# A change to a kernel

A Trainium2 kernel in raw Bass. Each change is traced through the code before it is run; then its result is given, and at the end why.

## The inputs

From the reference program:

~~~python
kernel_name = 'mk_hybrid_d1_jaxref_r4_e774d6'
~~~

The reference program's inputs, by name, type and shape:

~~~text
L0_attn_a_x: float32 [8, 2048, 256]
L0_attn_a_in_proj_w: float32 [512, 256]
L0_attn_a_sel_proj_w: float32 [2072, 256]
L0_attn_a_out_proj_w: float32 [256, 512]
L0_attn_a_A_log: float32 [8]
L0_attn_a_dt_bias: float32 [8]
L0_attn_a_rms_weight: float32 [512]
L0_attn_b_in_w: float32 [256, 768]
L0_attn_b_in_b: float32 [768]
L0_attn_b_short_w: float32 [768, 3]
L0_attn_b_short_b: float32 [768]
L0_attn_b_mlp_w1: float32 [3, 64]
L0_attn_b_mlp_b1: float32 [64]
L0_attn_b_mlp_w2: float32 [64, 64]
L0_attn_b_mlp_b2: float32 [64]
L0_attn_b_mlp_w3: float32 [64, 64]
L0_attn_b_mlp_b3: float32 [64]
L0_attn_b_mlp_wo: float32 [64, 256]
L0_attn_b_freq: float32 [1, 64]
L0_attn_b_filt_bias: float32 [256]
L0_attn_b_out_w: float32 [256, 256]
L0_attn_b_out_b: float32 [256]
L0_ffn_W_r: float32 [256, 256]
L0_ffn_W_k: float32 [256, 256]
L0_ffn_W_v: float32 [256, 256]
L0_ffn_mu_r: float32 [256]
L0_ffn_mu_k: float32 [256]
~~~

## The kernel

This version passes the check below. Parts that the changes do not touch are left out, as marked.

~~~python
import numpy as np
import concourse.bass as bass
from concourse import mybir
from collections import namedtuple
from contextlib import ExitStack
F32 = mybir.dt.float32
F32R = mybir.dt.float32r
ALU = mybir.AluOpType
ACT = mybir.ActivationFunctionType
BATCH, SEQ, DIM = 8, 2048, 256
HEADS, HEAD_U, STATE = 8, 64, 128
TOK = 128
CHUNKS = SEQ // TOK
TILES = BATCH * CHUNKS
COLS = TILES * HEADS
KT = DIM // 128
GROUP = 4
INNER = 3 * DIM
FILT = 64
LN_EPS, RMS_EPS = 1e-5, 1e-6
P_COS, P_SIN, P_A, P_G, P_RHO, P_W, P_EL, P_ET, P_ALL = 0, 8, 24, 40, 48, 56, 64, 72, 80
P_EARLY = P_G
BEYOND, TINY = 1e38, 1e-30
ROUND = 12582912.0
TWO_PI_HI = 6.28125
TWO_PI_LO = float(2.0 * np.pi - 6.28125)
SIN_LIMIT = 3.1415925
def wait(eng, sem, value):
    if isinstance(value, int) and value <= 0:
        return
    eng.wait_ge(sem, value)
def over(ap, n):
    return ap.unsqueeze(len(ap.shape)).broadcast_to(list(ap.shape) + [n])
def normalise_tokens(nc, ctx, t):
    sb = lambda name, shape, dt=F32: ctx.enter_context(nc.sbuf_tensor(name, shape, dt))
    ps = lambda name, shape, dt=F32: ctx.enter_context(nc.psum_tensor(name, shape, dt))
# ... lines 37 to 40 left out
    two = lambda name, shape: [sb(f"{name}{p}", shape) for p in range(2)]
    xn, stats, mean_var = two("xn_g", [128, 4, DIM]), two("stats_g", [128, 4, 6]), two("mean_var_g", [128, 4, 2])
    var_eps, rstd, xt = two("var_eps_g", [128, 4]), two("rstd_g", [128, 4]), two("xt_g", [128, 4, KT, TOK])
    p_tr = [[ps(f"p_tr{p}{k}", [128, 4 * TOK]) for k in range(KT)] for p in range(2)]
    p_scT, scT = [ps(f"p_scT{p}", [128, TOK]) for p in range(2)], two("scT_g", [128, TOK])
# ... lines 46 to 66 left out
    with nc.Block() as block:
# ... lines 68 to 77 left out
        def _(pool):
            g_ = nc.gpsimd
            g_.memset(t["ident"][:, :], 0.0)
# ... lines 81 to 88 left out
            g_.affine_select(out=t["ident"][:, :], in_=t["ident"][:, :], compare_op=ALU.not_equal, fill=1.0,
# ... lines 90 to 99 left out
            g_.tensor_tensor(t["bound"][:, :], t["upto"][:, :], t["ident"][:, :], ALU.subtract)
# ... lines 101 to 103 left out
            g_.tensor_tensor(t["bound"][:, :], t["bound"][:, :], t["ident"][:, :], ALU.add)
# ... lines 105 to 141 left out
        def _(pe):
            pe.wait_ge(consts, 2)
            pe.wait_ge(w_in, 16)
            def transpose(n, g, v):
# ... lines 146 to 148 left out
                for k in range(KT):
                    for q in range(4):
                        last = nc.tensor.transpose(p_tr[p][k][:, q * TOK:(q + 1) * TOK],
                                                   xn[p][:, q, k * 128:(k + 1) * 128], t["ident"][:, :])
# ... lines 153 to 162 left out
            def scalars_over(n, g, v):
# ... lines 164 to 166 left out
                nc.tensor.transpose(p_sc[p][:, :, :].rearrange("p q n -> p (q n)"), scT[p][:, :], t["ident"][:, :]).then_inc(scal_ready, 1)
# ... lines 168 to 173 left out
        def _(act):
            def copy_and_store(n, g, v):
# ... lines 176 to 179 left out
                for k in range(KT):
                    last = nc.scalar.copy(xt[p][:, :, k, :], p_tr[p][k][:, :].rearrange("p (q t) -> p q t", q=4))
# ... lines 182 to 185 left out
            def take_rows(n, g, v):
# ... lines 187 to 189 left out
                nc.scalar.copy(scT[p][:, :], p_scT[p][:, :]).then_inc(rows_taken, 1)
# ... lines 191 to 196 left out
def scan_and_filter(nc, ctx, t):
    sb = lambda name, shape, dt=F32: ctx.enter_context(nc.sbuf_tensor(name, shape, dt))
    sem = lambda name: ctx.enter_context(nc.semaphore(name))
    HALF = SEQ // 2
    params = sb("params_all", [128, TILES, P_ALL])
# ... lines 202 to 205 left out
    omd = sb("sp_omd", [128, COLS + HEADS])
    dt_bias, a_neg = sb("dt_bias", [128, HEADS]), sb("a_neg", [128, HEADS])
    el_rows = arr["dth"][:, :].rearrange("p (b n) -> p b n", b=BATCH)
    params_flat = params[:, :, :].rearrange("p t n -> p (t n)")
# ... lines 210 to 217 left out
    pp = [ctx.enter_context(nc.psum_tensor(f"p_sp{k}", [128, COLS], F32)) for k in range(3)]
# ... lines 219 to 224 left out
    as3 = lambda ap: ap.rearrange("p (t h) -> p t h", h=HEADS)
    col = lambda at: params[:, :, at:at + HEADS]
# ... lines 227 to 229 left out
    with nc.Block() as block:
        @block.sync
        def _(sp):
# ... lines 233 to 237 left out
            for half in range(2):
                rows = slice(half * FILT, (half + 1) * FILT)
                for dst, src in ((w2, "mlp_w2"), (w3, "mlp_w3"), (wo, "mlp_wo"), (freq_b, "freq_b")):
                    sp.dma_start(dst[rows, :], t[src]).then_inc(s["small_in"], 16)
# ... lines 242 to 250 left out
            sp.dma_start(t["params_dram"], params[:, :, :]).then_inc(s["stored"], 16)
# ... lines 252 to 285 left out
        def _(dve):
# ... lines 287 to 305 left out
            v_.tensor_tensor(as3(arr["dt"][:, :]), scal[:, :, 0:8],
                             dt_bias[:, :].unsqueeze(1).broadcast_to([128, TILES, HEADS]), ALU.add)
            v_.memset(omd[:, COLS:COLS + HEADS], 0.0)
# ... lines 309 to 319 left out
            v_.tensor_tensor(as3(arr["dth"][:, :]), as3(arr["dt"][:, :]), scal[:, :, 16:24], ALU.mult)
            v_.tensor_tensor(as3(arr["a"][:, :]), as3(arr["dt"][:, :]),
                             a_neg[:, :].unsqueeze(1).broadcast_to([128, TILES, HEADS]), ALU.mult)
# ... lines 323 to 361 left out
            v_.tensor_copy(col(P_A), as3(a_hi[:, :].bitcast(F32)))
            v_.tensor_tensor(col(P_A + HEADS), as3(arr["a"][:, :]), as3(a_hi[:, :].bitcast(F32)), ALU.subtract)
            v_.tensor_scalar(arr["e2"][:, :], arr["e1"][:, :], 1e-30, None, ALU.max)
            v_.tensor_copy(col(P_G), as3(arr["e1"][:, :]))
# ... lines 366 to 368 left out
            v_.scalar_tensor_tensor(out=col(P_RHO), in0=as3(arr["gam"][:, :]), scalar=TINY, in1=as3(arr["e1"][:, :]), op0=ALU.max, op1=ALU.mult)
            dve.wait_ge(s["scan_act"], SINES)
            pair = params[:, :, P_SIN:P_SIN + 16].rearrange("p t (h s) -> p t h s", s=2)
            v_.tensor_copy(col(P_COS), as3(arr["dt"][:, :]))
            v_.tensor_copy(pair[:, :, :, 1], as3(off))
            v_.tensor_scalar(pair[:, :, :, 0], as3(off), -1.0, None, ALU.mult)
            dve.wait_ge(s["scan_act"], EXPS)
            by_seq = params[:, :, :].rearrange("p (b c) n -> p b c n", b=BATCH)
            v_.memset(by_seq[:, :, 0, P_EL:P_ALL], 0.0)
            v_.memset(el_rows[0:HEADS, :, :], 0.0)
# ... lines 379 to 381 left out
            for n, (bank, k, half) in enumerate(outs):
                dve.wait_ge(s["layer_out"], 4 + n)
                c = slice(TOK - 1 + half * HALF, TOK - 1 + (half + 1) * HALF)
# ... lines 385 to 387 left out
        def _(act):
            s_ = nc.scalar
            act.wait_ge(s["scan_dve"], DT)
            act.wait_ge(s["small_in"], 16 * 12)
            s_.activation(arr["e1"][:, :], arr["m"][:, :], ACT.Exp, scale=-1.0)
            s_.activation(as3(arr["e2"][:, :]), t["scal"][:, :, 8:16], ACT.Exp, scale=-1.0)
            s_.activation(a_neg[:, :], a_neg[:, :], ACT.Exp)
            act.drain()
            s_.activation(arr["e1"][:, :], arr["e1"][:, :], ACT.Ln, bias=1.0)
            act.drain().then_inc(s["scan_act"], 1)
            act.wait_ge(s["reduced"], 1)
            s_.activation(h[:, :], r[:, :], ACT.Sin).then_inc(s["sine"], 1)
            act.wait_ge(s["weights_in"], 16 * 11)
            for raw, (hi, lo) in ((raw_bc, w_bc), (raw_u, w_u), (raw_in, in_w)):
                s_.copy(hi[:, :, :], raw).then_inc(s["weights_hi"], 1)
            act.wait_ge(s["reduced"], 2)
            s_.activation(h[:, :], r[:, :], ACT.Sin).then_inc(s["sine"], 1)
            act.wait_ge(s["scan_pe"], SUMS)
# ... lines 406 to 412 stand in the diff
            act.wait_ge(s["scan_dve"], TURNED)
            s_.activation(off, turn, ACT.Sin)
            s_.activation(arr["dt"][:, :], arr["m"][:, :], ACT.Sin)
            act.drain().then_inc(s["scan_act"], 1)
            act.wait_ge(s["reduced"], 3)
            s_.activation(h[:, :], r[:, :], ACT.Sin).then_inc(s["sine"], 1)
        @block.tensor
        def _(pe):
            mm = nc.tensor.matmul
            def filter_layer(layer):
                w, src = LAYERS[layer]
                wait(pe, s["sine"], layer)
                for half in range(2):
                    rows = slice(half * FILT, (half + 1) * FILT)
                    for q in range(2):
                        c = slice(q * 512, (q + 1) * 512)
                        if layer == 0:
                            last = mm(ph[rows, c], w[:, :], src[:, half * HALF + q * 512:half * HALF + (q + 1) * 512], start=True, stop=True)
                        else:
                            last = mm(ph[rows, c], w[rows, :], src[rows, c], start=True, stop=True)
# ... lines 433 to 437 left out
            for q in range(2):
                c = slice(q * 512, (q + 1) * 512)
                mm(pp[0][:, c], t["upto"][:, :], arr["dth"][:, c], start=True, stop=True)
                mm(pp[1][:, c], t["ones"][:, :], arr["dth"][:, c], start=True, stop=True)
            pe.wait_ge(s["scan_dve"], OMD)
            for q in range(2):
                c, c1 = slice(q * 512, (q + 1) * 512), slice(q * 512 + HEADS, (q + 1) * 512 + HEADS)
                mm(pp[2][:, c], t["nxt"][:, :], omd[:, c], start=True, stop=False)
                last = mm(pp[2][:, c], t["wrap"][:, :], omd[:, c1], start=False, stop=True)
# ... lines 447 to 449 left out
            for q in range(2):
                c = slice(q * 512, (q + 1) * 512)
                mm(pp[0][:, c], t["upto"][:, :], arr["a"][:, c], start=True, stop=True)
                mm(pp[1][:, c], t["after"][:, :], arr["a"][:, c], start=True, stop=True)
                last = mm(pp[2][:, c], t["ones"][:, :], arr["a"][:, c], start=True, stop=True)
            last.then_inc(s["scan_pe"], 1)
            pe.wait_ge(s["scan_act"], EL)
            for b in range(BATCH):
                last = mm(pp[0][:, b * TOK:(b + 1) * TOK], arr["a"][:, b * 128:(b + 1) * 128], t["upto"][:, :], start=True, stop=True)
# ... lines 459 to 461 left out
            for bank, k, half in outs:
                rows = slice(half * FILT, (half + 1) * FILT)
                for q in range(2):
                    c = slice(q * 512, (q + 1) * 512)
                    last = mm(bank[:, c], wo[rows, k * 128:(k + 1) * 128], h[rows, c], start=True, stop=True)
                last.then_inc(s["layer_out"], 1)
def mixer_and_first_ffn(nc, ctx, t):
    sb = lambda name, shape, dt=F32: ctx.enter_context(nc.sbuf_tensor(name, shape, dt))
    W4 = GROUP * STATE
    H64 = GROUP * HEAD_U
    QUAD = 4
    QUADS = TILES // QUAD
    SPAN = QUAD * TOK
    ident, upto, after, bound = t["ident"], t["upto"], t["after"], t["bound"]
    w_u, w_bc, in_w, after_r = t["w_u_sb"], t["w_bc_sb"], t["in_w_sb"], t["after_r"]
    w_out, in_b, short, all_taps_b = t["w_out_sb"], t["in_b_sb"], t["short_sb"], t["all_taps_b_sb"]
    w_r, w_k, w_v, mu, mu_rest = t["w_r_sb"], t["w_k_sb"], t["w_v_sb"], t["mu_sb"], t["mu_rest_sb"]
    keep, rms_eps = t["keep_sb"], t["rms_eps_sb"]
    two = lambda name, shape, dt=F32: [sb(f"{name}{p}", shape, dt) for p in range(2)]
    xnT_raw = two("xnT_raw", [128, KT, TOK])
    xnT = [two(f"xnT{p}", [128, KT, TOK], F32R) for p in range(2)]
    par = two("par", [128, QUAD, P_ALL])
    rot1, rot2 = two("rot1_", [128, W4]), two("rot2_", [128, W4])
    turned_b, turned_c = [two(f"turned_b{g}", [128, W4]) for g in range(2)], two("turned_c", [128, W4])
# ... lines 486 to 492 stand in the diff
    xn = {n: sb(f"xn_{n}", [128, QUAD, DIM]) for n in (1, 2)}
    minus_one = sb("minus_one", [128, 2])
    stats, mean_var, var_eps, rstd, minus_mean, shift = ({n: sb(f"{what}_{n}", [128] + shape) for n in (1, 2)} for what, shape in (
        ("stats", [QUAD, 6]), ("mean_var", [QUAD, 2]), ("var_eps", [QUAD]), ("rstd", [QUAD]), ("minus_mean", [QUAD]), ("shift", [QUAD])))
    x_rk, x_last, x_before = sb("x_rk", [128, 2, KT, SPAN]), sb("x_last", [128, KT]), sb("x_before", [128, KT])
    k_sq, gate = sb("k_sq", [128, KT, SPAN]), sb("gate", [128, QUAD, DIM])
    x2T = two("x2T", [128, KT, SPAN], F32R)
    conv, vx = sb("conv", [128, 6, SPAN]), sb("vx", [128, KT, SPAN])
    up_last, up_kept, up_before, halo, halo_more = (sb(n, [128, 6, 2]) for n in ("up_last", "up_kept", "up_before", "halo", "halo_more"))
    bank = [ctx.enter_context(nc.psum_tensor(f"bank{k}", [128, 512], F32)) for k in range(8)]
# ... lines 503 to 509 stand in the diff
    BY_GROUP = set(names[:19])
    s = {n: ctx.enter_context(nc.semaphore(n)) for n in names}
    PER_QUAD = dict.fromkeys(("store_x2", "store_x0", "store_vx", "first_column", "halo", "short_filter"), 1)
    PER_QUAD |= dict.fromkeys(("rstd1", "norm1", "xn_over", "shifted", "mixed", "key", "relu", "key_sq", "receptance", "tanh", "value", "gated",
                               "residual2", "rstd2", "norm2", "x2n_over", "x2_hi", "x2_lo", "load_xnT0", "load_xnT1", "load_el0", "load_el1"), 2)
    PER_QUAD |= dict.fromkeys(BY_GROUP, 2 * QUAD)
    PER_QUAD |= dict.fromkeys(("widen", "took", "taps"), 6)
    def wait_for(eng, step, i):
        if step[:-1] in BY_GROUP:
            step, i = step[:-1], 2 * i + int(step[-1])
        each = 16 if step.startswith(("load", "store")) else 1
# ... lines 521 to 527 stand in the diff
    Y_BANK, OUT_BANK, W_BANK = (1, 0, 1, 1), (1, 0, 1, 1), (1, 0, 1, 1, 0, 1)
    y_use, out_use = [(f"sum_over{q}", "mean_sq", 4, q - 2) for q in range(4)], [(f"project_out{q}", "residual1", 4, q - 2) for q in range(4)]
    w_use = [(f"widen{e}", "taps", 6, e - 12) for e in range(6)]
    x2n_use, xn_use = [(f"x2n{k}", "x2_lo", 2, k - 4) for k in range(2)], [(f"xn{k}", "mixed", 2, k - 2) for k in range(2)]
    key_use, r_use, v_use = ([(f"{what}{h}", by, 2, h - 2) for h in range(2)] for what, by in (("key", "relu"), ("receptance", "tanh"), ("value", "gated")))
    BANK_POST = ((x2n_use[0], y_use[1], w_use[1], out_use[1], w_use[4], xn_use[0], key_use[0], r_use[1], v_use[1]),
                 (y_use[0], out_use[0], x2n_use[1], w_use[0], w_use[2], w_use[3], w_use[5], y_use[2], xn_use[1], out_use[2], key_use[1], r_use[0], y_use[3], v_use[0], out_use[3]))
    def bank_read(eng, uses, key, n):
        at = [name for name, _, _, _ in uses].index(key)
        if isinstance(n, int):
            for m, (_, reader, each, off) in enumerate(uses):
                wait_for(eng, reader, each * (n - (0 if m < at else 1)) + off)
        else:
            _, reader, each, off = uses[at - 1]
            wait_for(eng, reader, each * n + (off - (0 if at else each)))
    BC = "bc"
    heads = lambda ap: ap.rearrange("p (h n) -> p h n", h=GROUP)
    all_heads = lambda ap: ap.rearrange("p (h n) -> p h n", h=HEADS)
    turned = lambda w, g, c: turned_c[g] if c else turned_b[g][w.q % 2]
    param = lambda at, w: par[w.p][:, w.q, at:at + HEADS]
    of_group = lambda at, w, g: par[w.p][:, w.q, at + g * GROUP:at + (g + 1) * GROUP]
# ... lines 549 to 552 left out
            def tile(q, lag, step, *args):
                i = QUAD * n + q - lag
                if 0 <= i < TILES:
                    step(i, Place(i // QUAD, i % QUAD, i // QUAD % 2), *args)
# ... lines 557 to 560 left out
    with nc.Block() as block:
        @block.sync
        def _(sp):
# ... lines 564 to 569 left out
            BLOCK = QUAD * TOK * DIM
            rows = lambda name, off: flat[name][bass.ds(off, BLOCK)].rearrange("(q p c) -> p q c", q=QUAD, p=TOK)
            def load_xnT(i, w):
                block_at, freed = at(i * (TOK * DIM)), at(i - 2)
                wait_for(sp, "split_rest", freed)
                sp.dma_start(xnT_raw[w.q % 2][:, :, :], flat["xnT_dram"][bass.ds(block_at, TOK * DIM)]
                             .rearrange("(p k n) -> p k n", p=128, k=KT)).then_inc(s[f"load_xnT{w.q % 2}"], 16)
            def load_el(i, w):
                rows_at, freed = at(i * (HEADS * TOK)), at(2 * i - 2)
                wait(sp, s["take_y"], freed)
                src = el_rows[bass.ds(rows_at, HEADS * TOK)]
# ... lines 581 to 583 left out
            def load_par(n, pp):
                par_at, freed = at(n * (QUAD * P_ALL)), at(n * QUAD - QUAD)
                taken = at(n * (2 * QUAD) - 2 * QUAD)
                wait(sp, s["carry_state"], freed)
                wait(sp, s["take_y"], taken)
                sp.dma_start(par[pp][:, :, :], flat["params_dram"][:, bass.ds(par_at, QUAD * P_ALL)]
                             .rearrange("p (q n) -> p q n", q=QUAD)).then_inc(s[f"load_par{pp}"], 16)
            def load_x(n, pp):
# ... lines 592 to 594 left out
                sp.dma_start(x[pp][:, :, :], rows("x", block_at)).then_inc(s[f"load_x{pp}"], 16)
            def store_x2(n, pp):
                block_at, last = at(n * BLOCK), at(2 * n + 1)
                wait_for(sp, "residual2", last)
                sp.dma_start(rows("x2_dram", block_at), x[pp][:, :, :]).then_inc(s["store_x2"], 16)
# ... lines 600 to 621 left out
        def _(pe):
            mm, tp = nc.tensor.matmul, nc.tensor.transpose
            pe.wait_ge(s["setup"], 1)
            def project_bc(i, w, g, c):
                wait_for(pe, "split_rest", i)
                wait_for(pe, f"rotate_{BC[c]}{1 - g}", i - 1 + g)
                for n, (p, q, k) in enumerate(SPLIT):
                    last = mm(p_bc[c][:, :], xnT[w.q % 2][p][:, k, :], w_bc[q][:, k, c * 1024 + g * W4:c * 1024 + (g + 1) * W4],
                              start=(n == 0), stop=(n == len(SPLIT) - 1))
                last.then_inc(s[f"project_{BC[c]}"], 1)
            def decay_logs(i, w, g):
                wait_for(pe, f"steps{g}", i)
                bank_read(pe, BANK_ARG, f"logs{g}", i)
                mm(p_arg[:, :], after_r[:, :], steps[0][:, :], start=True, stop=False)
                mm(p_arg[:, :], after_r[:, :], steps[1][:, :], start=False, stop=True).then_inc(s["logs"], 1)
            def project_u(i, w):
                wait_for(pe, "split_rest", i)
                bank_read(pe, BANK_GRAM, "values", i)
                for n, (p, q, k) in enumerate(SPLIT):
                    last = mm(p_gram[:, :], xnT[w.q % 2][p][:, k, :], w_u[q][:, k, :], start=(n == 0), stop=(n == len(SPLIT) - 1))
                last.then_inc(s["values"], 1)
            def turn_over(i, w, g, c):
                wait_for(pe, f"turn_{BC[c]}{g}", i)
                bank_read(pe, BANK_TR, f"over_{BC[c]}{g}", i + g)
                for h in range(GROUP):
                    last = tp(p_tr[:, h * TOK:(h + 1) * TOK], turned(w, g, c)[:, h * STATE:(h + 1) * STATE], ident[:, :])
                last.then_inc(s[f"over_{BC[c]}"], 1)
            def gram(i, w, g):
                wait_for(pe, f"copy_b{g}", i)
                wait_for(pe, f"copy_c{g}", i)
                bank_read(pe, BANK_GRAM, f"gram{g}", i + 1)
                for h in range(GROUP):
                    c = slice(h * TOK, (h + 1) * TOK)
                    last = mm(p_gram[:, c], turned_t[g][0][:, c], turned_t[g][1][:, c], start=True, stop=True)
# ... lines 656 to 662 stand in the diff
                    for from_state in range(2):
                        for e in range(2):
                            h = 2 * pair + e
                            v, r = slice((g * GROUP + h) * HEAD_U, (g * GROUP + h + 1) * HEAD_U), slice(h * TOK, (h + 1) * TOK)
                            if from_state:
                                last = mm(p_y[e * 64:(e + 1) * 64, H64 + pair * TOK:H64 + (pair + 1) * TOK], state[w.q % 2][:, v], turned_t[g][1][:, r],
                                          start=True, stop=True)
                            else:
                                mm(p_y[e * 64:(e + 1) * 64, to], u_g[:, v], mix[g][:, r], start=True, stop=True)
                last.then_inc(s["outputs"], 1)
            def new_state(i, w):
# ... lines 674 to 683 stand in the diff
                mm(p_post[Y_BANK[q]][:, 0:1], y_sum[:, :], t["ones"][:, 0:1], start=True, stop=True).then_inc(s["sum_over"], 1)
            def project_out(j, w, n, q):
                wait_for(pe, "take_y1", j)
                bank_read(pe, BANK_POST[OUT_BANK[q]], f"project_out{q}", n)
                for k in range(4):
                    last = mm(p_post[OUT_BANK[q]][:, 0:DIM], yT[w.q % 2][:, k * TOK:(k + 1) * TOK], w_out[:, k, :], start=(k == 0), stop=(k == 3))
                last.then_inc(s["project_out"], 1)
            def xn_over(n, pp):
                wait_for(pe, "norm1", 2 * n + 1)
                for k in range(KT):
                    bank_read(pe, BANK_POST[k], f"xn{k}", n + 1)
                    for q in range(QUAD):
                        last = tp(p_post[k][:, q * TOK:(q + 1) * TOK], xn[1][:, q, k * 128:(k + 1) * 128], ident[:, :])
                    last.then_inc(s["xn_over"], 1)
            def key(n, pp, e):
                wait_for(pe, "mixed", 2 * n + 1)
                bank_read(pe, BANK_POST[e], f"key{e}", n + 1)
                for k in range(KT):
                    last = mm(p_post[e][:, :], w_k[:, k, e * 128:(e + 1) * 128], x_rk[:, 1, k, :], start=(k == 0), stop=(k == KT - 1))
                last.then_inc(s["key"], 1)
            def receptance(n, pp, h):
                bank_read(pe, BANK_POST[1 - h], f"receptance{h}", n + 1)
                for q in range(2):
                    for k in range(KT):
                        last = mm(p_post[1 - h][:, q * DIM:(q + 1) * DIM], x_rk[:, 0, k, (2 * h + q) * TOK:(2 * h + q + 1) * TOK], w_r[:, k, :],
                                  start=(k == 0), stop=(k == KT - 1))
                last.then_inc(s["receptance"], 1)
            def value(n, pp, h):
                wait_for(pe, "key_sq", 2 * n + 1)
                bank_read(pe, BANK_POST[1 - h], f"value{h}", n + 1)
                for q in range(2):
                    for e in range(KT):
                        last = mm(p_post[1 - h][:, q * DIM:(q + 1) * DIM], k_sq[:, e, (2 * h + q) * TOK:(2 * h + q + 1) * TOK], w_v[:, e, :],
                                  start=(e == 0), stop=(e == KT - 1))
                last.then_inc(s["value"], 1)
            def x2n_over(n, pp):
                wait_for(pe, "norm2", 2 * n + 1)
                for k in range(KT):
                    bank_read(pe, BANK_POST[k], f"x2n{k}", n + 2)
                    for q in range(QUAD):
                        last = tp(p_post[k][:, q * TOK:(q + 1) * TOK], xn[2][:, q, k * 128:(k + 1) * 128], ident[:, :])
                    last.then_inc(s["x2n_over"], 1)
            def widen(n, pp, e):
                wait_for(pe, "x2_lo", 2 * n + 1)
                bank_read(pe, BANK_POST[W_BANK[e]], f"widen{e}", n + 2)
                for m, (p, q, k) in enumerate(SPLIT):
                    last = mm(p_post[W_BANK[e]][:, :], in_w[q][:, k, e * 128:(e + 1) * 128], x2T[p][:, k, :],
                              start=(m == 0), stop=(m == len(SPLIT) - 1))
                last.then_inc(s["widen"], 1)
            def body(tile, quad, n):
                for q in range(QUAD):
# ... lines 735 to 742 left out
                    tile(q, 2, sum_over, n, q)
# ... lines 744 to 760 left out
                        quad(1, value, 1)
                    tile(q, 1, new_state)
                    tile(q, 0, turn_over, 0, 1)
                    tile(q, 2, project_out, n, q)
                    if q == 1:
                        quad(2, widen, 3)
                    if q == 2:
                        quad(1, key, 0)
# ... lines 769 to 774 stand in the diff
                        quad(1, key, 1)
                    tile(q, 0, decay_logs, 1)
                    if q == 0:
                        quad(2, x2n_over)
                    if q == 1:
                        quad(2, widen, 5)
            rounds(body)
        @block.scalar
        def _(act):
            s_ = nc.scalar
            def split_xnT(i, w):
                wait_for(act, f"load_xnT{w.q % 2}", 2 * w.n + w.q // 2)
                for user in ("project_b1", "project_c1", "values"):
                    wait_for(act, user, i - 2)
                s_.copy(xnT[w.q % 2][0][:, :, :], xnT_raw[w.q % 2][:, :, :]).then_inc(s["split_hi"], 1)
            def exponentials(i, w, g):
                wait_for(act, f"logs{g}", i)
                wait_for(act, f"mix{g}", i - 1)
                s_.activation(decay[g][:, :], p_arg[:, :], ACT.Exp).then_inc(s["exp"], 1)
            def own_bounds(i, w, g):
                wait_loaded(act, "load_par", w)
                wait_for(act, f"own{g}", i - 1)
                for h in range(GROUP):
                    last = s_.activation(own[g][:, h * TOK:(h + 1) * TOK], bound[:, :], ACT.Identity,
                                         scale=par[w.p][:, w.q, P_RHO + g * GROUP + h:P_RHO + g * GROUP + h + 1])
                last.then_inc(s["diagonal"], 1)
            def copy_turned(i, w, g, c):
                wait_for(act, f"over_{BC[c]}{g}", i)
                wait_for(act, f"gram{g}", i - 1)
# ... lines 804 to 809 stand in the diff
                s_.activation(y_sq[:, :], yT[w.q % 2][:, :], ACT.Square, scale=float((HEADS * HEAD_U) ** -0.5)).then_inc(s["square_y"], 1)
            def mean_square(j, w, q):
                wait_for(act, "sum_over", j)
                wait_for(act, "scan_rstd", j - 1)
                s_.activation(ms_eps[:, :], p_post[Y_BANK[q]][:, 0:1], ACT.Identity, bias=rms_eps[:, :]).then_inc(s["mean_sq"], 1)
            def normalised(n, pp, which, half):
                wait_for(act, f"rstd{which}", 2 * n + half)
                wait_for(act, "xn_over" if which == 1 else "x2n_over", 2 * (n - 1) + 1)
                for q in (2 * half, 2 * half + 1):
                    last = s_.activation(xn[which][:, q, :], x[pp][:, q, :], ACT.Identity, scale=rstd[which][:, q:q + 1], bias=shift[which][:, q:q + 1])
                last.then_inc(s[f"norm{which}"], 1)
            def earlier_token(n, pp, k):
# ... lines 822 to 825 left out
                s_.copy(x_last[:, k:k + 1], p_post[k][:, SPAN - 1:SPAN])
                for which in range(2):
                    last = s_.activation(x_rk[:, which, k, 1:SPAN], p_post[k][:, 0:SPAN - 1], ACT.Identity, scale=mu_rest[:, which, k:k + 1])
                last.then_inc(s["shifted"], 1)
            def relu_squared(n, pp, e):
                wait_for(act, "key", 2 * n + e)
                wait_for(act, "value", 2 * (n - 1) + 1)
                s_.activation(k_sq[:, e, :], p_post[e][:, :], ACT.Relu).then_inc(s["relu"], 1)
                act.drain()
                s_.activation(k_sq[:, e, :], k_sq[:, e, :], ACT.Square).then_inc(s["key_sq"], 1)
            def tanh(n, pp, h):
                wait_for(act, "receptance", 2 * n + h)
                wait_for(act, "residual2", 2 * (n - 1) + h)
                s_.activation(gate[:, 2 * h:2 * h + 2, :], p_post[1 - h][:, :].rearrange("p (q c) -> p q c", q=2), ACT.Tanh, scale=0.5).then_inc(s["tanh"], 1)
            def x2_hi(n, pp, k):
                wait_for(act, "x2n_over", 2 * n + k)
                wait_for(act, "widen", 6 * (n - 1) + 5)
                s_.copy(x2T[0][:, k, :], p_post[k][:, :]).then_inc(s["x2_hi"], 1)
            def take_up(n, pp, e):
# ... lines 845 to 850 left out
                s_.activation(up_last[:, e, :], column[:, SPAN - 2:SPAN], ACT.Identity, bias=in_b[:, e:e + 1])
                s_.activation(conv[:, e, :], column[:, :], ACT.Identity, scale=short[:, e, 2:3], bias=all_taps_b[:, e:e + 1]).then_inc(s["took"], 1)
            split_xnT(0, Place(0, 0, 0))
            def body(tile, quad, n):
                for q in range(QUAD):
# ... lines 856 to 862 left out
                    tile(q, 2, square_y)
# ... lines 864 to 878 left out
                    if q == 1:
                        quad(2, take_up, 1)
                        quad(2, take_up, 2)
                    tile(q, 0, copy_turned, 0, 1)
                    if q == 0:
                        quad(2, normalised, 2, 0)
                    if q == 1:
                        quad(2, take_up, 3)
# ... lines 887 to 892 stand in the diff
                        quad(1, normalised, 1, 0)
                        quad(1, normalised, 1, 1)
                        quad(2, take_up, 4)
                    if q == 2:
                        quad(1, relu_squared, 1)
            rounds(body)
        @block.gpsimd
        def _(pool):
# ... lines 901 to 906 stand in the diff
            pool.drain().then_inc(s["setup"], 1)
            def split_xnT(i, w):
                wait_for(pool, "split_hi", i)
                g_.tensor_tensor(xnT[w.q % 2][1][:, :, :], xnT_raw[w.q % 2][:, :, :], xnT[w.q % 2][0][:, :, :].bitcast(F32),
                                 ALU.subtract).then_inc(s["split_rest"], 1)
            def masked_steps(i, w, g):
                wait_loaded(pool, "load_par", w)
                wait_for(pool, f"logs{1 - g}", i - 1 + g)
                for p in range(2):
                    last = g_.tensor_tensor(heads(steps[p][:, :]), upto[:, :].unsqueeze(1).broadcast_to([128, GROUP, TOK]),
                                            over(of_group(P_A + p * HEADS, w, g), TOK), ALU.mult)
                last.then_inc(s["steps"], 1)
            def add_turned(i, w, g, c):
                wait_for(pool, f"rotate_{BC[c]}{g}", i)
                wait_for(pool, f"over_{BC[c]}{g}", i - 1)
                if c == 0:
                    wait_for(pool, "new_state", i - 2)
                g_.tensor_tensor(turned(w, g, c)[:, :], rot1[c][:, :], rot2[c][:, :], ALU.add).then_inc(s[f"turn_{BC[c]}"], 1)
            def decay_values(i, w):
                wait_for(pool, "gate_values", i)
                wait_for(pool, "new_state", i - 1)
# ... lines 928 to 935 stand in the diff
                wait_for(pool, "sum_over", j - 1)
                g_.tensor_tensor(half_sum[:, :], y_sq[:, 0:256], y_sq[:, 256:512], ALU.add)
                pool.drain()
                g_.tensor_tensor(y_sum[:, :], half_sum[:, 0:128], half_sum[:, 128:256], ALU.add).then_inc(s["pair_sums"], 1)
            def scan_rstd(j, w):
                wait_for(pool, "mean_sq", j)
                wait_for(pool, "residual1", j - 1)
                g_.tensor_tensor(y_rstd[:, :], ms_eps[:, :], t["minus_half"][:, 0:1], ALU.pow).then_inc(s["scan_rstd"], 1)
            def layer_rstd(n, pp, which, half):
                wait_for(pool, f"residual{which}", 4 * n + 2 * half + 1 if which == 1 else 2 * n + half)
                wait_for(pool, f"norm{which}", 2 * (n - 1) + half)
                c = slice(2 * half, 2 * half + 2)
# ... lines 948 to 959 left out
            def before_filter(n, pp):
# ... lines 961 to 964 left out
                g_.tensor_tensor(up_before[:, :, :], up_kept[:, :, :], over(in_b[:, :], 2), ALU.subtract)
# ... lines 966 to 972 left out
            def body(tile, quad, n):
                for q in range(QUAD):
                    tile(q, -1, split_xnT)
                    tile(q, 2, pair_sums)
# ... lines 977 to 981 left out
                    tile(q, 2, scan_rstd)
# ... lines 983 to 997 left out
        def _(dve):
            v_ = nc.vector
            def rotate(i, w, g, c):
                cos = over(of_group(P_COS, w, g), STATE)
                sin = par[w.p][:, w.q, P_SIN + 2 * g * GROUP:P_SIN + 2 * (g + 1) * GROUP]
                parts = lambda ap: ap.rearrange("p (h s n) -> p h s n", h=GROUP, s=2)
# ... lines 1004 to 1006 left out
                v_.tensor_tensor(heads(rot1[c][:, :]), heads(p_bc[c][:, :]), cos, ALU.mult)
                v_.tensor_tensor(parts(rot2[c][:, :]), parts(p_bc[c][:, :])[:, :, ::-1, :],
                                 over(sin.rearrange("p (h s) -> p h s", s=2), STATE // 2), ALU.mult).then_inc(s[f"rotate_{BC[c]}"], 1)
            def gate_values(i, w):
                wait_for(dve, "values", i)
                wait_for(dve, "weigh_values", i - 1)
                wait_for(dve, "outputs1", i - 1)
                v_.tensor_tensor(all_heads(u_g[:, :]), all_heads(p_gram[:, :]), over(param(P_G, w), HEAD_U), ALU.mult).then_inc(s["gate_values"], 1)
# ... lines 1015 to 1023 left out
            def take_y(i, w, g):
                wait_for(dve, f"outputs{g}", i)
                if g == 0:
                    wait_for(dve, "project_out", i - 2)
                    wait_for(dve, "square_y", i - 2)
                wait(dve, s[f"load_el{w.q % 2}"], 32 * (2 * w.n + w.q // 2 + 1))
                v_.tensor_tensor(y_from[g][:, :], p_y[:, H64:], el[w.q % 2][:, 2 * g:2 * g + 2, :], ALU.mult)
                dve.drain()
                v_.tensor_tensor(yT[w.q % 2][:, g * H64:(g + 1) * H64], p_y[:, 0:H64], y_from[g][:, :], ALU.add).then_inc(s["take_y"], 1)
# ... lines 1033 to 1039 stand in the diff
                dve.drain()
                for q in places:
                    v_.bn_aggr(mean_var[which][:, q, :], stats[which][:, q, :])
                dve.drain()
                c = slice(places[0], places[-1] + 1)
                v_.tensor_scalar(var_eps[which][:, c], mean_var[which][:, c, 1], LN_EPS, None, ALU.add).then_inc(s[by], 1)
            def residual1(j, w, n, q):
                wait_for(dve, "project_out", j)
                wait_for(dve, "scan_rstd", j)
# ... lines 1049 to 1094 left out
            def body(tile, quad, n):
                for q in range(QUAD):
# ... lines 1097 to 1126 left out
                    tile(q, 1, carry_state)
# ... lines 1128 to 1132 left out
                    tile(q, 0, gate_values)
# ... lines 1134 to 1138 left out
def long_convolution(nc, ctx, t):
    sb = lambda name, shape, dt=F32: ctx.enter_context(nc.sbuf_tensor(name, shape, dt))
    sem = lambda name: ctx.enter_context(nc.semaphore(name))
    U, Q, SLOTS = 4, 4, 8
    H, LAGS64 = TOK // 2, 2 * CHUNKS
    PAIRS, QUADS = DIM // 2, DIM // U
    ident = t["ident"]
# ... lines 1146 to 1165 left out
    def copy_upper(eng, name, copy, n):
        slot, (a, b) = n % SLOTS, PARTS[name]
        eng.wait_ge(toep_in[slot], 32 * (n // SLOTS + 1))
        copy(toep[slot][QTR:2 * QTR, a:b], toep[slot][0:QTR, a + QTR:b + QTR])
        copy(toep[slot][H + QTR:H + 2 * QTR, a:b], toep[slot][H:H + QTR, a + QTR:b + QTR]).then_inc(upper_by[name], 1)
    ROW = TOK - 1 + SEQ
    taps = t["taps_dram"].rearrange("d n -> (d n)")
    with nc.Block() as block:
        @block.sync
        def _(sp):
            flat = {n: t[n].rearrange("c t n -> (c t n)") for n in ("vxT_dram", "x0T_dram", "yT_dram")}
            QUAD = U * TILES * TOK
            rows = lambda name, m: flat[name][m * QUAD:(m + 1) * QUAD].rearrange("(u t n) -> t u n", u=U, t=TILES)
# ... lines 1179 to 1184 left out
            def fetch(m):
                wait(sp, yv_ready, U * (m - Q + 1))
                sp.dma_start(vt[m % Q][:, :, :], rows("vxT_dram", m)).then_inc(quad_in[m % Q], 16)
                sp.dma_start(x0t[m % Q][:, :, :], rows("x0T_dram", m)).then_inc(quad_in[m % Q], 16)
            def store(m):
                wait(sp, yv_ready, U * (m + 1))
                sp.dma_start(rows("yT_dram", m), yv[m % Q][:, :, :]).then_inc(yv_out[m % Q], 16)
# ... lines 1192 to 1209 left out
        def _(act):
            def copy_signal(n, p):
                act.wait_ge(sig_over, n + 1)
                wait(act, conv_ready, n - 1)
                for c in range(2):
                    for h in range(2):
                        last = nc.scalar.copy(sig[p][c * H:(c + 1) * H, :, 1 + h::2],
                                              p_sig[p][0:H, (2 * c + h) * TILES:(2 * c + h + 1) * TILES].rearrange("p (b c) -> p b c", b=BATCH))
                last.then_inc(sig_ready, 1)
            def copy_odd_sums(n, p):
                wait(act, conv_ready, n + 1)
                wait(act, ys_ready, n - 1)
                for c in range(2):
                    last = nc.scalar.copy(odd_y[p][:, c, :], p_y[p][c][H:2 * H, 0:2 * TILES])
                last.then_inc(odd_ready, 1)
            act.wait_ge(ready, 1)
            for n in range(AHEAD):
                copy_upper(act, "act", nc.scalar.copy, n)
            for n in range(PAIRS):
                copy_signal(n, n % 2)
                if n + AHEAD < PAIRS:
                    copy_upper(act, "act", nc.scalar.copy, n + AHEAD)
# ... lines 1232 to 1241 left out
        def _(pe):
            mm, tp = nc.tensor.matmul, nc.tensor.transpose
            pe.wait_ge(ready, 1)
            def signal_over(n):
# ... lines 1246 to 1249 left out
                for c in range(2):
                    for h in range(2):
                        last = tp(p_sig[n % 2][0:H, (2 * c + h) * TILES:(2 * c + h + 1) * TILES],
                                  vt[q][:, 2 * (n % 2) + c, (1 - h) * H:(2 - h) * H], ident[:, :])
                last.then_inc(sig_over, 1)
            def convolve(n):
                p = n % 2
                for by in upper_by.values():
# ... lines 1258 to 1261 left out
                for lag in range(LAGS64):
                    odd = lag % 2
                    first = lag - 1 if lag == 1 else lag
                    for c in range(2):
                        last = mm(by_seq(p_y[p][c][odd * H:(odd + 1) * H, 0:2 * TILES])[:, :, first:],
# ... lines 1267 to 1270 left out
            def back_over(n):
# ... lines 1272 to 1274 left out
                for c in range(2):
                    for h in range(2):
                        last = tp(p_back[p][:, c * TOK + h * H:c * TOK + (h + 1) * H], ys[p][:, c, h, :], ident[0:H, 0:H])
# ... lines 1278 to 1318 left out
def project_and_second_ffn(nc, ctx, t):
    sb = lambda name, shape, dt=F32: ctx.enter_context(nc.sbuf_tensor(name, shape, dt))
    two = lambda name, shape: [sb(f"{name}_{p}", shape) for p in range(2)]
# ... lines 1322 to 1327 left out
    ident = t["ident"]
# ... lines 1329 to 1334 left out
    stats, mean_var, var_eps, rstd = sb("stats3", [128, 6]), two("mean_var3", [128, 2]), two("var_eps3", [128, 1]), two("rstd3", [128, 1])
    xn, xT, dx = two("xn3", [128, DIM]), two("xT3", [128, KT, TOK + 1]), two("dx3", [128, KT, TOK])
    x_r, x_k, tanh_r, k_sq = two("x_r3", [128, KT, TOK]), two("x_k3", [128, KT, TOK]), two("tanh3", [128, DIM]), two("k_sq3", [128, KT, TOK])
    k_pos, gated = two("k_pos3", [128, 256]), two("gated3", [128, DIM])
    minus_mean, shift, minus_one = sb("minus_mean3", [128, 1]), two("shift3", [128, 1]), sb("minus_one3", [128, 1])
    bank = [ctx.enter_context(nc.psum_tensor(f"bank3_{k}", [128, 512], F32)) for k in range(8)]
    p_proj, p_tr, p_rk, p_v = bank[0:2], bank[2:4], bank[4:6], bank[6:8]
    def wait_for(eng, step, i):
        wait(eng, s[step], i + 1)
# ... lines 1344 to 1359 left out
    with nc.Block() as block:
# ... lines 1361 to 1426 left out
        def _(act):
            s_ = nc.scalar
            def copy_xT(g, v):
# ... lines 1430 to 1434 left out
                s_.copy(xT[p][:, :, 1:TOK + 1], p_tr[p][:, 0:DIM].rearrange("p (k n) -> p k n", k=KT)).then_inc(s["copy2nd_xT"], 1)
            def normalise(g, v):
# ... lines 1437 to 1439 left out
                s_.activation(xn[p][:, :], x3[v % R][:, :], ACT.Identity, scale=rstd[p][:, :], bias=shift[p][:, :]).then_inc(s["norm2nd"], 1)
            def r_and_k(g, v):
# ... lines 1442 to 1445 left out
                s_.activation(k_pos[p][:, :], p_rk[p][:, DIM:512], ACT.Relu)
                act.drain()
                s_.activation(k_sq[p][:, :, :], k_pos[p][:, :].rearrange("p (k n) -> p k n", k=KT), ACT.Square)
                s_.activation(tanh_r[p][:, :], p_rk[p][:, 0:DIM], ACT.Tanh, scale=0.5).then_inc(s["r_and_k2"], 1)
# ... lines 1450 to 1455 left out
        def _(pe):
            mm, tp = nc.tensor.matmul, nc.tensor.transpose
            pe.wait_ge(s["weights2_in"], 32)
            def project(g, v):
# ... lines 1460 to 1462 left out
                for k in range(KT):
                    last = mm(p_proj[p][:, 0:DIM], yv[v % SLOTS][:, k, :], out_w[:, k, :], start=(k == 0), stop=(k == KT - 1))
                last.then_inc(s["project2"], 1)
            def xn_over(g, v):
# ... lines 1467 to 1469 left out
                for k in range(KT):
                    last = tp(p_tr[p][:, k * TOK:(k + 1) * TOK], xn[p][:, k * 128:(k + 1) * 128], ident[:, :])
                last.then_inc(s["xn2nd_over"], 1)
            def receptance_key(g, v):
# ... lines 1474 to 1476 left out
                for e in range(KT):
                    for k in range(KT):
                        mm(p_rk[p][:, DIM + e * TOK:DIM + (e + 1) * TOK], w_k[:, k, e * 128:(e + 1) * 128], x_k[p][:, k, :],
                           start=(k == 0), stop=(k == KT - 1))
                for k in range(KT):
                    last = mm(p_rk[p][:, 0:DIM], x_r[p][:, k, :], w_r[:, k, :], start=(k == 0), stop=(k == KT - 1))
                last.then_inc(s["receptance_key2"], 1)
            def value(g, v):
# ... lines 1485 to 1487 left out
                for k in range(KT):
                    last = mm(p_v[p][:, 0:DIM], k_sq[p][:, k, :], w_v[:, k, :], start=(k == 0), stop=(k == KT - 1))
# ... lines 1490 to 1534 left out
def build(nc, t):
    with ExitStack() as ctx:
        const = lambda name, dt=F32: ctx.enter_context(nc.sbuf_tensor(name, [128, 128], dt))
        for n in ("ident", "upto", "after", "ones", "nxt", "wrap", "bound"):
# ... lines 1539 to 1541 left out
        t["params_dram"] = nc.dram_tensor("params_dram", (128, TILES, P_ALL), F32, kind="Internal").ap()
# ... lines 1543 to 1573 left out
def kernel(**inputs):
# ... lines 1575 to 1581 left out
    order = (_np.arange(2 * HEADS)[:, None] * STATE
             + _np.concatenate([_np.arange(0, STATE, 2), _np.arange(1, STATE, 2)])[None]).reshape(-1)
# ... lines 1584 to 1588 left out
    arrays = {
        "x": a["a_x"].reshape(TILES * TOK, DIM),
        "w_scal": a["a_sel_proj_w"][2 * HEADS * STATE:].T,
# ... lines 1592 to 1610 left out
~~~

## The check

Each version is built for the chip and then run in the instruction-level simulator with its race detector on. The run must end, and the outputs must be finite and agree with the reference within bounds. A version can fail by a data race, a semaphore race, a deadlock, NaN or inf, wrong values, a read of memory that it has not written, or a refusal by the build. The simulator fills memory that was never written with NaN and refuses most reads of bytes that still belong to an earlier tile.

## Change 1, to the kernel above

~~~diff
--- before.py
+++ after.py
@@ -406,7 +406,9 @@
             act.wait_ge(s["weights_done"], 1)
             s_.activation(col(P_EL), as3(pp[0][:, :]), ACT.Exp).then_inc(s["scan_act"], 1)
             s_.activation(col(P_W), as3(pp[1][:, :]), ACT.Exp)
-            s_.activation(col(P_ET), as3(pp[2][:, :]), ACT.Exp)
+            for e in range(2):
+                rows = slice(e * HEAD_U, (e + 1) * HEAD_U)
+                s_.activation(params[rows, :, P_ET:P_ET + HEADS // 2], as3(pp[2][rows, :])[:, :, e::2], ACT.Exp)
             act.wait_ge(s["scan_pe"], ROWS)
             s_.activation(el_rows, pp[0][:, :].rearrange("p (b n) -> p b n", b=BATCH), ACT.Exp)
             act.drain().then_inc(s["scan_act"], 1)
@@ -486,7 +488,7 @@
     turned_t = [two(f"turned_t{g}", [128, W4]) for g in range(2)]
     steps = two("steps", [128, W4], F32R)
     decay, own, mix = two("decay", [128, W4]), two("own", [128, W4]), two("mix", [128, W4])
-    u_g, u_w, state = sb("u_g", [128, 512]), sb("u_w", [128, 512]), two("state", [128, 512])
+    u_g, u_w, state, state_p = sb("u_g", [128, 512]), sb("u_w", [128, 512]), two("state", [128, 512]), two("state_p", [128, 512])
     y_from, yT, el = two("y_from", [128, H64]), two("yT", [128, 512]), two("el", [128, 4, TOK])
     y_sq, half_sum, y_sum, ms_eps, y_rstd = sb("y_sq", [128, 512]), sb("half_sum", [128, 256]), sb("y_sum", [128, 128]), sb("ms_eps", [128, 1]), sb("y_rstd", [128, 1])
     x = two("x_quad", [128, QUAD, DIM])
@@ -503,7 +505,7 @@
     p_bc, p_tr, p_arg, p_gram, p_y, p_post = bank[0:2], bank[2], bank[3], bank[4], bank[5], bank[6:8]
     p_state = p_arg
     names = ("project_b project_c rotate_b rotate_c turn_b turn_c over_b over_c copy_b copy_c steps logs exp diagonal own gram mix outputs take_y "
-             "values gate_values weigh_values new_state fade carry_state split_hi split_rest sum_over mean_sq square_y pair_sums scan_rstd project_out "
+             "values gate_values weigh_values new_state fade carry_state turn_state copy_state split_hi split_rest sum_over mean_sq square_y pair_sums scan_rstd project_out "
              "residual1 rstd1 norm1 xn_over first_column shifted mixed key relu key_sq receptance tanh value gated residual2 rstd2 norm2 "
              "x2n_over x2_hi x2_lo widen took taps halo short_filter setup load_xnT0 load_xnT1 load_par0 load_par1 load_x0 load_x1 load_el0 load_el1 "
              "store_x2 store_x0 store_vx").split()
@@ -521,7 +523,7 @@
         wait(eng, s[step], min(i + 1, PER_QUAD.get(step, QUAD) * QUADS) * each if isinstance(i, int) else (i + 1) * each)
     def wait_loaded(eng, what, w):
         wait(eng, s[f"{what}{w.p}"], 16 * ((w.n - w.p) // 2 + 1) if isinstance(w.n, int) else 8 * (w.n + (2 - w.p)))
-    BANK_TR = (("over_c1", "copy_c1", 1, -1), ("over_b1", "copy_b1", 1, -1), ("over_c0", "copy_c0", 1, 0), ("over_b0", "copy_b0", 1, 0))
+    BANK_TR = (("over_c1", "copy_c1", 1, -1), ("over_b1", "copy_b1", 1, -1), ("over_c0", "copy_c0", 1, 0), ("over_b0", "copy_b0", 1, 0), ("turn_state", "copy_state", 1, -1))
     BANK_ARG = (("logs0", "exp0", 1, 0), ("new_state", "carry_state", 1, -1), ("logs1", "exp1", 1, 0))
     BANK_GRAM = (("gram0", "mix0", 1, -1), ("gram1", "mix1", 1, -1), ("values", "gate_values", 1, 0))
     BANK_Y = (("outputs0", "take_y0", 1, -1), ("outputs1", "take_y1", 1, -1))
@@ -656,7 +658,7 @@
                 last.then_inc(s["gram"], 1)
             def outputs(i, w, g):
                 wait_for(pe, f"mix{g}", i)
-                wait_for(pe, "carry_state", i - 1)
+                wait_for(pe, "copy_state", i - 1)
                 bank_read(pe, BANK_Y, f"outputs{g}", i + 1)
                 for pair in range(2):
                     to = slice(pair * TOK, (pair + 1) * TOK)
@@ -674,10 +676,17 @@
                 wait_for(pe, "weigh_values", i)
                 bank_read(pe, BANK_ARG, "new_state", i + 1)
                 for h in range(HEADS):
-                    v = slice(h * HEAD_U, (h + 1) * HEAD_U)
-                    last = mm(p_state[:, v], turned(w, h // GROUP, 0)[:, (h % GROUP) * STATE:(h % GROUP + 1) * STATE], u_w[:, v],
-                              start=True, stop=True)
+                    pair, e = h // 2, h % 2
+                    last = mm(p_state[e * 64:(e + 1) * 64, pair * STATE:(pair + 1) * STATE], u_w[:, h * HEAD_U:(h + 1) * HEAD_U],
+                              turned(w, h // GROUP, 0)[:, (h % GROUP) * STATE:(h % GROUP + 1) * STATE], start=True, stop=True)
                 last.then_inc(s["new_state"], 1)
+            def turn_state(i, w):
+                wait_for(pe, "carry_state", i)
+                bank_read(pe, BANK_TR, "turn_state", i + 1)
+                for pair in range(4):
+                    c = slice(pair * 128, (pair + 1) * 128)
+                    last = tp(p_tr[:, c], state_p[1 - w.q % 2][:, c], ident[:, :])
+                last.then_inc(s["turn_state"], 1)
             def sum_over(j, w, n, q):
                 wait_for(pe, "pair_sums", j)
                 bank_read(pe, BANK_POST[Y_BANK[q]], f"sum_over{q}", n)
@@ -769,6 +778,7 @@
                     tile(q, 1, outputs, 1)
                     tile(q, 0, turn_over, 0, 0)
                     tile(q, 0, project_u)
+                    tile(q, 1, turn_state)
                     if q == 1:
                         quad(2, widen, 4)
                     if q == 2:
@@ -804,6 +814,10 @@
                 if c == 1:
                     wait_for(act, f"outputs{g}", i - 1)
                 s_.copy(turned_t[g][c][:, :], p_tr[:, :]).then_inc(s[f"copy_{BC[c]}"], 1)
+            def copy_state(i, w):
+                wait_for(act, "turn_state", i)
+                wait_for(act, "outputs1", i - 1)
+                s_.copy(state[1 - w.q % 2][:, :], p_tr[:, :]).then_inc(s["copy_state"], 1)
             def square_y(j, w):
                 wait_for(act, "take_y1", j)
                 wait_for(act, "pair_sums", j - 1)
@@ -887,6 +901,7 @@
                     if q == 2:
                         quad(1, relu_squared, 0)
                     tile(q, 0, copy_turned, 0, 0)
+                    tile(q, 1, copy_state)
                     if q == 0:
                         quad(2, normalised, 2, 1)
                     if q == 1:
@@ -901,6 +916,7 @@
             g_ = nc.gpsimd
             for p in range(2):
                 g_.memset(state[p][:, :], 0.0)
+                g_.memset(state_p[p][:, :], 0.0)
             g_.memset(x_last[:, :], 0.0)
             g_.memset(minus_one[:, :], -1.0)
             g_.memset(up_last[:, :, :], 0.0)
@@ -928,8 +944,8 @@
                 g_.tensor_tensor(all_heads(u_w[:, :]), all_heads(u_g[:, :]), over(param(P_W, w), HEAD_U), ALU.mult).then_inc(s["weigh_values"], 1)
             def fade_state(i, w):
                 wait_for(pool, "carry_state", i - 1)
-                wait_for(pool, "outputs1", i - 1)
-                g_.tensor_tensor(all_heads(state[1 - w.q % 2][:, :]), all_heads(state[w.q % 2][:, :]), over(param(P_ET, w), HEAD_U),
+                wait_for(pool, "turn_state", i - 2)
+                g_.tensor_tensor(heads(state_p[1 - w.q % 2][:, :]), heads(state_p[w.q % 2][:, :]), over(par[w.p][:, w.q, P_ET:P_ET + HEADS // 2], STATE),
                                  ALU.mult).then_inc(s["fade"], 1)
             def pair_sums(j, w):
                 wait_for(pool, "square_y", j)
@@ -1033,7 +1049,7 @@
             def carry_state(i, w):
                 wait_for(dve, "fade", i)
                 wait_for(dve, "new_state", i)
-                v_.tensor_tensor(state[1 - w.q % 2][:, :], p_state[:, :], state[1 - w.q % 2][:, :], ALU.add).then_inc(s["carry_state"], 1)
+                v_.tensor_tensor(state_p[1 - w.q % 2][:, :], p_state[:, :], state_p[1 - w.q % 2][:, :], ALU.add).then_inc(s["carry_state"], 1)
             def moments(which, places, src, by):
                 for q in places:
                     v_.bn_stats(stats[which][:, q, :], src[:, q, :])
~~~

### Trace

1. The hunks, in order.
 - Scan ACT: the single P_ET exponential over `pp[2]` becomes two, on partitions 0–63 and 64–127, each writing four columns, 72:76.
 - Mixer buffers: `state_p`, two of [128, 512] fp32, 4 KiB per partition.
 - Names: `turn_state` and `copy_state` semaphores.
 - `BANK_TR`: a fifth use of `p_tr`.
 - `outputs`: waits `copy_state` in place of `carry_state`.
 - `new_state`: operands swapped, output at partitions e*64, columns pair*128. New PE step `turn_state`, after `project_u` at lag 1.
 - ACT step `copy_state`, after `copy_turned, 0, 0` at lag 1.
 - Pool: memset of `state_p`; fade now on `state_p`, its `outputs1` wait replaced by `turn_state` of i-2.
 - DVE: `carry_state` on `state_p`.

2. Layout. Does the turned state land where `outputs` reads it? For h = 5, pair = 2 and e = 1: `new_state` writes partitions 64:128, columns 256:384, with [64 units, 128 state]. The operands are `u_w` [128 tokens, 64] stationary and `turned` [128 tokens, 128] moving. Transposing columns 256:384 gives [128 state, 128] whose columns 64:128 are head 5, that is overall 320:384. `outputs` reads `v` = 5*64 : 6*64 = 320:384. The layout agrees.

3. Fade factor. Partition e*64+u, pair slot p needs head 2p+e. The source `as3(pp[2][rows, :])[:, :, e::2]` is [64, 128, 4], giving heads e, e+2, e+4, e+6, and the destination is [64, 128, 4]. `pp[2]` comes from the `ones` matmul, so each partition holds the sum. In fade, `heads(...)` is [128, 4, 128] and `over(par[...72:76], 128)` is [128, 4, 128]. The values are right. Pool touches only SBUF here; ACT reads PSUM. Both are legal.

4. Names. `BY_GROUP = set(names[:19])` ends at `take_y`, the 19th name, and the two insertions come after `carry_state`. Neither "turn_stat" nor "copy_stat" is in the set, so no suffix is stripped. Both increment once per tile, which is the default QUAD per quad. The counts hold.

5. The `p_tr` bank. In round r PE issues over_c0(r), over_b0(r), then turn_state(r-1), matching the tuple order. For a register n, `turn_state` waits `uses[3]`, `copy_b0` at r. In the next round over_c1 has at = 0 and waits `copy_state` at n + (-1 - 1) = n-2; in round r+1 that is r-1, the tile just turned. For a register n it no longer waits `copy_b0` directly, but `turn_state(r-1)` did, and copy_state follows it. No TensorE write can meet an ACT read in this bank.

6. Buffers `state` and `state_p` over tiles. Tile 0: fade writes `state_p[1]` from zeroed `state_p[0]`, carry adds to `state_p[1]`, turn reads it, copy writes `state[1]`, and outputs(1) waits `copy_state` ≥ 1. Tile 1: fade reads `state_p[1]` after carry(0) and writes `state_p[0]`.
 Tile 2 writes `state_p[1]` again: its last PE reader is turn_state(0), covered by `wait_for(pool, "turn_state", i - 2)`. Pool's own read by fade(1) precedes through carry(1), which waited `fade`.
 copy_state(2) overwrites `state[1]`, read by outputs(1); `wait_for(act, "outputs1", i - 1)` orders it, and group 0's matmuls precede group 1's since the Trainium skill's TensorE page says MATMULs complete in program order. Tile 127 behaves the same way, with its copy unread. Dropping fade's `outputs1` wait is sound because fade no longer touches `state`.

7. Initial contents. Both pairs are memset before `pool.drain().then_inc(s["setup"], 1)`, and PE waits `setup`. Chunk 0 factors are zeroed by the memset of `by_seq[:, :, 0, P_EL:P_ALL]`, so the state resets per sequence.

8. Can PE stall at turn_state(r-1)? It needs carry(r-1), hence new_state(r-1), which is earlier in the same PE round, and fade(r-1), which needs carry(r-2) and turn_state(r-3). `decay_logs, 1` later in the same round already required carry(r-1) through `BANK_ARG`. The newly exposed PE steps between are widen 4 and key 1. Part of the DVE order before `carry_state` is left out, but no printed line closes a cycle.

9. Column tiles. Heads of even and odd e write partitions 0:64 and 64:128 of one bank, each with start=True and stop=True, with no partial group open. First-matmul clearing affects only bits per quadrant. Data survives.

10. Space. The growth is 4 KiB; the total cannot be formed because several weight and `t` allocations are left out.

11. Is all of `params` still written? The offsets are P_ET = 72 and P_ALL = 80. The old line wrote `col(P_ET)`, columns 72:80, for all 128 tiles. The new lines write only `P_ET:P_ET + HEADS // 2`, columns 72:76. The memset to P_ALL covers chunk index 0 of each sequence, 8 tiles of 128. For the other 120 tiles, columns 76:80 have no printed writer: COS 0:8, SIN 8:24, A 24:40, G 40:48, RHO 48:56, W 56:64 and EL 64:72 all stop short.

12. Who reads them? `sp.dma_start(t["params_dram"], params[:, :, :])` reads all 80 columns. Then `load_par` fetches `QUAD * P_ALL` columns per quad. Compute never reads 76:80: fade takes 72:76. So the outputs are not affected numerically, yet the store itself reads 120*4 fp32 per partition that no printed line writes. These hold the simulator's NaN unless a left-out line writes them or an earlier stage used the same addresses, and that allocation is left out.

13. Weighing. The state path, the new bank turn and the semaphores close on printed lines. The one fault is the full-width parameter store over columns 76:80, without a printed writer in 120 tiles and met on every schedule before the mixer starts. The forecast is a refused read of unwritten memory; the doubt is whether a copy of dead bytes is caught and whether stale earlier data lies there.

Verdict before the run: it reads memory that it has not written, or goes out of bounds (chance of passing: 40 in 100).

### Result

The version read memory that it had not written, or went out of bounds.

~~~text
RuntimeError: Attempt to read data for sbuf tensor params_all (id: 53) accessed memory that's potentially conflicting with
  - xg0 (line 35, 
~~~

## Trying a fix

Steps 11 and 12 found this: `params_all` is `params`, and columns 76:80 lack a printed writer in 120 tiles. The cut message's `xg0`, with its line 35, is likely the earlier stage's tensor there. The repair can write those columns before the store; one disjoint DVE memset does.

~~~diff
--- before.py
+++ after.py
@@ -375,5 +375,6 @@
             dve.wait_ge(s["scan_act"], EXPS)
             by_seq = params[:, :, :].rearrange("p (b c) n -> p b c n", b=BATCH)
-            v_.memset(by_seq[:, :, 0, P_EL:P_ALL], 0.0)
+            v_.memset(by_seq[:, :, 0, P_EL:P_ET + HEADS // 2], 0.0)
+            v_.memset(params[:, :, P_ET + HEADS // 2:P_ALL], 0.0)
             v_.memset(el_rows[0:HEADS, :, :], 0.0)
             dve.drain().then_inc(s["scan_dve"], 1)
~~~

The two memsets cover disjoint columns: 64:76 for the first chunk of each sequence, 76:80 for all 128 tiles. Every byte of the store is then written, ahead of the likely drain in lines 379 to 381 that already publishes these writes. No semaphore count or space total changes. The remaining risk is a fault in the new state path, which the first run likely never reached; its bank uses and waits agree on the printed lines. Chance of passing: 84 in 100.

The patched version passed the check.

The pass bears out that columns 76:80 lacked a writer and that the new state path agrees with the reference in the simulator; the patched version was not run on a chip. The memset satisfies the check by giving the store defined bytes, and nothing of the change is given up. It only quiets the check: no printed compute reads columns 76:80, so by the printed code the outputs are the same with or without it. It keeps four unused columns in every load and store. The same memset could stand earlier in the DVE block. The drain that the try calls likely is in fact printed: the patch's last context line is `dve.drain().then_inc(s["scan_dve"], 1)`, after the memsets. What stays left out is the wait that `sp` makes before the store to `t["params_dram"]`.

## Why change 1 failed

The rule, given with the check, refuses most reads of bytes that were never written or still belong to an earlier tile. Before the change the full-width exponential into `col(P_ET)` wrote the last columns in all tiles. The message does not name the reading instruction; the store to `t["params_dram"]` is the likely one.

On a chip the store would copy stale bytes to DRAM and `load_par` would bring them back, but every printed use of the fade factor takes 72:76. By the printed code only the checker objects; not run on a chip.

The trace in hindsight. Step 11 decided it, by comparing the columns written with `P_ALL`, and step 12 named the full-width store that likely reads them. Recounted on the printed lines: 128 - 8 = 120 tiles, 4 columns each; both steps hold.

Step 12 left open whether an earlier stage had used those addresses; the message settles that, since it names another tensor there. If the store is the reader, as is likely, it also settles step 13's doubt whether a plain copy of dead bytes is caught.

The patched version keeps the state path, and its run gave no complaint about the layout, bank order and buffer reuse of steps 2 to 9 in the simulator. Step 8 rested partly on left-out DVE order. Step 10 formed no space total, and the run settles that the buffers fit.

To carry over. When a change narrows the columns written into a packed buffer, compare the new written range with every whole-buffer read, DMA stores included, even where no later compute uses the dropped columns.
